# A change to a kernel

A Trainium2 kernel in Tile. Each change is traced through the code before it is run; then its result is given, and at the end why.

## The inputs

From the reference program:

~~~python
kernel_name = 'mk_flamingo_gated_d2_seqx_r4_202b23'
~~~

The reference program's inputs, by name, type and shape:

~~~text
x: float32 [16, 256, 256]
ctx_1024: float32 [16, 77, 256]
fside_BxSxS2_0: float32 [16, 256, 77]
mask_BxSxS2_ik1: int32 [16, 256, 77]
g_xattn: float32 [2]
g_ffn: float32 [2]
L0_xattn_ln1_g: float32 [256]
L0_xattn_ln1_b: float32 [256]
L0_xattn_ln2_g: float32 [256]
L0_xattn_ln2_b: float32 [256]
L0_xattn_Wq: float32 [256, 1024]
L0_xattn_Wkv: float32 [256, 2048]
L0_xattn_Wo: float32 [1024, 256]
L0_ffn_router_w: float32 [8, 256]
L0_ffn_expert_weights: float32 [8, 256, 256]
L1_xattn_wq_k: float32 [256, 256]
L1_xattn_wq_b: float32 [256]
L1_xattn_wk_k: float32 [256, 256]
L1_xattn_wk_b: float32 [256]
L1_xattn_wv_k: float32 [256, 256]
L1_xattn_wv_b: float32 [256]
L1_xattn_wo_k: float32 [256, 256]
L1_xattn_wo_b: float32 [256]
L1_ffn_Wq: float32 [256, 512]
L1_ffn_Wk: float32 [256, 512]
L1_ffn_Wv: float32 [256, 512]
L1_ffn_Wqa: float32 [256, 64]
L1_ffn_Wqb: float32 [64, 512]
L1_ffn_Wka: float32 [256, 64]
L1_ffn_Wkb: float32 [64, 512]
L1_ffn_Wg1a: float32 [256, 16]
L1_ffn_Wg1b: float32 [16, 512]
L1_ffn_bg1: float32 [512]
L1_ffn_Wg2a: float32 [256, 16]
L1_ffn_Wg2b: float32 [16, 512]
L1_ffn_bg2: float32 [512]
L1_ffn_We: float32 [256, 4]
L1_ffn_Wga: float32 [256, 64]
L1_ffn_Wgb: float32 [64, 512]
L1_ffn_norm_w: float32 [64]
L1_ffn_Wo: float32 [512, 256]
~~~

## The kernel

This version passes the check below. Parts that the changes do not touch are left out, as marked.

~~~python
from contextlib import ExitStack
import numpy as np
import concourse.bass as bass
import concourse.tile as tile
from concourse import mybir
from concourse._compat import with_exitstack
from concourse.masks import make_identity
F32 = mybir.dt.float32
I32 = mybir.dt.int32
AF = mybir.ActivationFunctionType
ALU = mybir.AluOpType
AX = mybir.AxisListType
PSUM = bass.MemoryType.PSUM
P = 128
B, S, D = 16, 256, 256
# ... lines 16 to 26 left out
    def __init__(self, tc, engine, tied=True):
        self.tc, self.engine, self.tied = tc, engine, tied
# ... lines 29 to 33 left out
def flamingo_kernel(tc: tile.TileContext, t, out):
    nc = tc.nc
    with tc.tile_pool(name="flag", bufs=1) as fp:
        check = {n: fp.tile(shape, F32, tag=n, name=n) for n, shape in (
            ("esum", [P, 2 * S]), ("rsum", [P, S]), ("most", [P, 2 * B]), ("uneven", [P, B]),
            ("gates", [P, 2 * B]), ("second", [P, 16]), ("logs", [P, 2 * B]),
# ... lines 40 to 48 left out
def layers(ctx: ExitStack, tc: tile.TileContext, t, out, check):
# ... lines 50 to 63 left out
    def load_w(name, rows, cols, pool=cp):
        w = pool.tile([P, rows // P, cols], F32, tag=name, name=name)
        src = t[name].rearrange("(k p) f -> p k f", p=P)
        step = min(rows // P, max(1, (1 << 20) // (P * cols * 4)))
        for k in range(0, rows // P, step):
            nc.sync.dma_start(out=w[:, k:k + step, :], in_=src[:, k:k + step, :])
# ... lines 70 to 112 left out
        before, offs = (ws1.tile(shape, F32, tag=n, name=n) for n, shape in (
            ("before", [P, 5, 32]), ("offs", [P, 2, 2, 8])))
# ... lines 115 to 123 left out
    ident = const("ident", [P, P])
    make_identity(nc, ident)
# ... lines 126 to 139 left out
    def layernorm(dst, src, p, n):
# ... lines 141 to 143 left out
        for i in range(n):
            dve3.bn_stats(bst[:p, i, :], src[:, i, :])
            dve3.bn_aggr(mv[:p, i, :], bst[:p, i, :])
        rsqrt_eps(rstd[:p, :n], mv[:p, :n, 1], 1.0, n, p)
        for i in range(n):
            dve3.tensor_scalar(dst[:, i, :], src[:, i, :], mv[:p, i, 0:1], rstd[:p, i:i + 1],
                                    ALU.subtract, ALU.mult)
    def moments(src, p=P, n=2, by_act=False):
# ... lines 152 to 154 left out
        for i in range(n):
            dve.bn_stats(bst[:p, i, :], src[:, i, :])
# ... lines 157 to 168 left out
    def normed(dst, src, mv, rs, p=P, n=2):
        for i in range(n):
            act.activation(dst[:, i, :], src[:, i, :], AF.Identity, bias=rs[:p, 1, i:i + 1],
# ... lines 172 to 177 left out
    def softmax_last(pool, tag, src, shape):
        a = shape[1]
        mx = st.tile([P, a], F32, tag=tag + "mx", name=tag + "mx")
        dve3.tensor_reduce(mx, src, AX.X, ALU.max)
        e = pool.tile(shape, F32, tag=tag, name=tag)
        dve3.tensor_tensor(e, src, bc(mx, shape, 2), ALU.subtract)
# ... lines 184 to 200 left out
    NK, KC = S + S2, 111
    def stage0():
        with ExitStack() as sx:
# ... lines 204 to 208 left out
            def bank(name):
                return pss.tile([P, 512], F32, tag="ps", name=name)
# ... lines 211 to 218 left out
            def keys_values(b):
                kvT[b] = w2.tile([P, 2, NK], F32, tag="kvT", name="kvT")
                for k in range(2):
                    ps = bank("tr")
                    for i in range(2):
                        nc.tensor.transpose(ps[:, i * P:(i + 1) * P], xn[b][:, i, k * P:(k + 1) * P], ident)
                    nc.tensor.transpose(ps[:, S:NK], cn[b][:, 0, k * P:(k + 1) * P], ident[:S2, :S2])
# ... lines 226 to 269 left out
            def values(b, m, i, p, den):
# ... lines 271 to 273 left out
                for j in range(2):
                    ps = bank("pT")
                    for c in range(3):
                        nc.tensor.transpose(ps[:KC, c * P:(c + 1) * P], p[:, j, c * KC:(c + 1) * KC], ident)
                    src = ps[:KC, :3 * P].rearrange("p (c q) -> p c q", c=3)
                    if j == 0:
                        nc.scalar.copy(pT[:, j], src)
                    else:
                        nc.vector.tensor_copy(pT[:, j], src)
# ... lines 283 to 291 left out
            def project(b):
                for i in range(2):
                    oT = w2.tile([P, 8, P], F32, tag="oT", name="oT")
                    for h in range(2):
                        ps = bank("oT")
                        for m in range(4):
                            nc.tensor.transpose(ps[:, m * P:(m + 1) * P],
                                                o[b][:, i, (4 * h + m) * P:(4 * h + m + 1) * P], ident)
# ... lines 300 to 325 left out
    class Route:
# ... lines 327 to 335 left out
        def norm(self, b):
            self.xn[b] = ws1.tile([P, 2, D], F32, tag=f"rxn{b % 2}", name="rxn")
            normed(self.xn[b], xs[b], *self.mv.pop(b))
        def turn(self, b, bank, portion=None):
# ... lines 340 to 347 left out
            for k in range(2):
                for i in range(2):
                    pe.transpose(ps[:, (2 * k + i) * P:(2 * k + i + 1) * P], xn[:, i, k * P:(k + 1) * P], ident)
            act.copy(xnT, ps.rearrange("p (k s) -> p k s", k=2))
        def logits(self, b, bank):
            ps, xnT = bank("rt"), self.xnT.pop(b)
# ... lines 354 to 362 left out
        def exps(self, b):
            z = self.ps.pop(b)[:, :, :8]
# ... lines 365 to 385 left out
        def weigh(self, b):
            (h1, h2), (m2, den) = self.hs[b], self.m2.pop(b)
# ... lines 388 to 404 left out
        def weighted(self, b):
            if b < 0:
                return []
            w, add, xn = self.e.pop(b), self.add.pop(b), self.xn.pop(b)
# ... lines 409 to 423 left out
        def place(self, b):
            (_, h1, h2), ps, count = self.hs.pop(b), self.ps.pop(b), check["rows"][:, b // 8]
            base = st.tile([P, 2, 2, 8], F32, tag="base", name="base")
            at = st.tile([P, 2, 2, 2, 8], F32, tag="at", name="at")
            row = st.tile([P, 2, 2, 2], F32, tag="row", name="row")
# ... lines 429 to 443 left out
        def next_gather(self):
            if not self.gathers:
                return
            b, i, k = self.gathers.pop(0)
# ... lines 448 to 463 left out
    def stage0_fast():
        with ExitStack() as sx:
# ... lines 466 to 469 left out
                return pairs.tile([P, 2, 512], F32, tag="ps", name=name)
            def bank(name):
                return pair(name)[:, 0, :]
# ... lines 473 to 486 left out
            def normed_y(b):
                y[b] = w1.tile([P, 2, D], F32, tag="y", name="y")
                normed(y[b], xs[b], *mvs.pop((b, "x")))
            def normed_all(b):
                xn[b] = w1.tile([P, 2, D], F32, tag="xn", name="xn")
                normed(xn[b], y.pop(b), *mvs.pop((b, "y")))
                if b in c_new:
                    n = c_count(c_new[b])
                    cn[b] = w1.tile([P, 1, D], F32, tag="cn", name="cn")
                    normed(cn[b][:n], cs[b][:n].unsqueeze(1), *mvs.pop((b, "c")), n, 1)
            def turn(b):
# ... lines 498 to 501 left out
                for k in range(2):
                    ps = both[:, k, :]
                    for i in range(2):
                        pe.transpose(ps[:, i * P:(i + 1) * P], xn[b][:, i, k * P:(k + 1) * P], ident)
                    if n:
                        pe.transpose(ps[:, S:S + n], cn[b][:n, 0, k * P:(k + 1) * P], ident[:n, :n])
# ... lines 508 to 528 left out
            def all_values(b, turns=lambda *a: None, between=()):
# ... lines 530 to 546 left out
                for c in range(2):
# ... lines 548 to 552 left out
                    if between:
                        between.pop(0)()
# ... lines 555 to 569 left out
            def scores(b, g):
                x_qk = qk.pop((b, g))
# ... lines 572 to 639 left out
            def warm(src, n):
                ps = bank("warm")
                for _ in range(n):
                    pe.matmul(ps[:, :D], ones, src, start=True, stop=True)
# ... lines 644 to 714 left out
            return pss.tile([P, 512], F32, tag="ps", name=name)
# ... lines 716 to 722 left out
    def w3_load(name, shape, src=None):
        x = c3(name, shape)
        src = t[src or name]
        weights.append((x, src if len(src.shape) == len(shape) else src.rearrange("(k p) f -> p k f", p=P)))
# ... lines 727 to 735 left out
    def load_weights(n):
        for x, src in weights[:n]:
            nc.sync.dma_start(out=x, in_=src)
# ... lines 739 to 741 left out
    def normed_T(pool, bank, xn):
        xnT = pool.tile([P, 2, S], F32, tag="xnT", name="xnT")
        ps = bank("tr")
        for k in range(2):
            for i in range(2):
                nc.tensor.transpose(ps[:, (2 * k + i) * P:(2 * k + i + 1) * P], xn[:, i, k * P:(k + 1) * P], ident)
        nc.scalar.copy(xnT, ps.rearrange("p (k s) -> p k s", k=2))
        return xnT
    def stage1():
        with ExitStack() as sx:
# ... lines 752 to 754 left out
            def bank(name):
                return pss.tile([P, 512], F32, tag="ps", name=name)
            def route(b):
# ... lines 758 to 760 left out
                ps = bank("rt")
# ... lines 762 to 805 left out
    def stage2():
        with ExitStack() as sx:
# ... lines 808 to 811 left out
            def bank(name):
                return pss.tile([P, 512], F32, tag="ps", name=name)
            def prepare(b):
# ... lines 815 to 825 left out
                for k in range(2):
                    nc.tensor.transpose(ps[:, k * S2:(k + 1) * S2], cs[b][:, k * P:(k + 1) * P], ident[:S2, :S2])
# ... lines 828 to 873 left out
            def values(b, i, pg, den, v):
                pT = w2.tile([S2, 16, P], F32, tag="pT", name="pT")
                for g in range(4):
                    ps = bank("pT")
                    for j in range(4):
                        nc.tensor.transpose(ps[:S2, j * P:(j + 1) * P], pg[:, 4 * g + j, :], ident)
                    src = ps[:S2, :].rearrange("p (j q) -> p j q", j=4)
                    if g == 3:
                        nc.vector.tensor_copy(pT[:, 4 * g:4 * g + 4, :], src)
                    else:
                        nc.scalar.copy(pT[:, 4 * g:4 * g + 4, :], src)
# ... lines 885 to 893 left out
                for k in range(2):
                    nc.tensor.transpose(ps[:, k * P:(k + 1) * P], o[:, k * P:(k + 1) * P], ident)
# ... lines 896 to 915 left out
    def stage1_fast(keep, prep, bank):
        with ExitStack() as sx:
# ... lines 918 to 923 left out
                return psx.tile([P, 512], F32, tag="ps", name=name)
# ... lines 925 to 935 left out
            def mask(b):
                mk = mks.pop(b)
# ... lines 938 to 974 left out
            def turned(u):
                x, _, e, lo, hi = place_of(u)
                ps = own_bank("xT")
                for i in range(lo, hi):
                    for k in range(2):
                        pe.transpose(ps[:, (2 * (i - lo) + k) * P:(2 * (i - lo) + k + 1) * P],
                                     xin[x][:, i, k * P:(k + 1) * P], ident)
# ... lines 982 to 984 left out
            def expert(u):
                x, half, e, lo, hi = place_of(u)
                ps, xt = own_bank("ex"), xT.pop(u)
# ... lines 988 to 997 left out
            last = B - 1
            half = 8 * per
            def weighted():
                for x in route.weighted(last):
                    x()
            weighted = []
            def weigh_rows(n):
                if n == 0:
                    weighted.extend(route.weighted(last))
                weighted[n]()
            steps = {0: [(route.ranks, last - 1, bank)], 1: [(route.place, last - 1), (route.stats, last)],
                     3: [(route.norm, last)], 5: [(route.turn, last, bank)], 6: [(route.logits, last, bank)],
                     7: [(route.exps, last)], 8: [(route.choose, last)], 9: [(route.weigh, last)],
                     10: [(route.ranks, last, bank), (weigh_rows, 0)], 11: [(weigh_rows, 1), (route.place, last)],
# ... lines 1012 to 1015 left out
            for n in range(4):
                steps.setdefault(2 + n, []).append((route.scatter, last - 1, n))
                steps.setdefault(13 + n, []).append((route.scatter, last, n))
# ... lines 1019 to 1044 left out
    class Prepare:
# ... lines 1046 to 1054 left out
        def norm(self, b):
            self.xn[b] = self.pool.tile([P, 2, D], F32, tag="xn", name="xn")
            normed(self.xn[b], xs[b], *self.mv.pop(b))
# ... lines 1058 to 1062 left out
        def turn(self, b):
            x, ps = self.xn.pop(b), self.bank("tr")
            xnT = self.xnT[b] = self.pool.tile([P, 2, S], F32, tag="xnT", name="xnT")
            for k in range(2):
                for i in range(2):
                    pe.transpose(ps[:, (2 * k + i) * P:(2 * k + i + 1) * P], x[:, i, k * P:(k + 1) * P], ident)
            act.copy(xnT, ps.rearrange("p (k s) -> p k s", k=2))
        def queries(self, b):
            xnT, ps = self.xnT.pop(b), self.bank("q")
# ... lines 1072 to 1078 left out
    def stage2_fast(prep, bank, begin):
        with ExitStack() as sx:
# ... lines 1081 to 1091 left out
            def scores(b, c):
# ... lines 1093 to 1101 left out
                if c == 0:
                    gpx[b] = bank("gpx")
                    act.copy(gpx[b][:S2, :S], gps.pop(b))
# ... lines 1105 to 1109 left out
            def values(b, c):
# ... lines 1111 to 1114 left out
                for lo, x in ((0, pgs.pop((b, c))), (S, es.pop((b, c)))):
# ... lines 1116 to 1124 left out
            def outputs(b, c):
                ps, rd = ods.pop((b, c))
# ... lines 1127 to 1130 left out
            def project(b):
                ps, x = bank("proj"), oT.pop(b)
# ... lines 1133 to 1176 left out
    def stage3():
        with ExitStack() as sx:
# ... lines 1179 to 1181 left out
            def bank(name):
                return pss.tile([P, 512], F32, tag="ps", name=name)
            def tokens(i):
                return slice(i * P, (i + 1) * P)
            def prepare(b):
# ... lines 1187 to 1189 left out
                low = w2.tile([P, 2, S], F32, tag="low", name="low")
                for c in range(2):
                    ps = bank("low")
# ... lines 1193 to 1195 left out
                    if c == 0:
                        nc.vector.tensor_copy(low[:, c, :], ps[:, :S])
                    else:
                        nc.vector.tensor_scalar(low[:, c, :], ps[:, :S], vec[:, V_ONE:V_ONE + 1], None, ALU.add)
                ps = bank("rt")
                for i in range(2):
                    for k in range(2):
                        nc.tensor.matmul(ps[:, 4 * i:4 * i + 4], xnT[:, k, tokens(i)], we3[:, k, :],
# ... lines 1204 to 1210 left out
                for i in range(2):
                    nc.tensor.transpose(ps[:4, i * P:(i + 1) * P], hot[:, i, :], ident)
                    nc.tensor.transpose(ps[:4, (2 + i) * P:(3 + i) * P], rw[:, i, :], ident)
# ... lines 1214 to 1216 left out
                for i in range(2):
                    nc.tensor.matmul(same[:, tokens(i)], hT[:, 0, tokens(i)], hT[:, 0, tokens(i)],
# ... lines 1219 to 1232 left out
                for i in range(2):
                    ps = bank("v")
                    for k in range(2):
                        nc.tensor.matmul(ps, xnT[:, k, tokens(i)], wv3[:, k, :], start=k == 0, stop=k == 1)
                    nc.scalar.copy(v[:, i, :], ps)
                    ps = bank("k2")
                    nc.tensor.matmul(ps, low[64:P, 0, tokens(i)], lbk[64:P, :], start=True, stop=True)
# ... lines 1240 to 1251 left out
                    for n, (lo, hi) in enumerate(((64, 81), (96, 113), (0, 64))):
                        ps = bank("z")
                        nc.tensor.matmul(ps, low[lo:hi, 1, tokens(i)], lbg[lo:hi, :], start=True, stop=True)
# ... lines 1255 to 1264 left out
                return b, xnT, low, em, am, v, k2, gk, gw, o
            def factors(m, n, xnT, low, em, k2, gk):
# ... lines 1267 to 1273 left out
                else:
                    for i in range(2):
                        nc.tensor.transpose(kq[:, tokens(i)], k2[:, i, cols], ident)
                    nc.tensor.matmul(kq[:, S:], lbk[:64, cols], low[:64, 0, :], start=True, stop=True)
# ... lines 1278 to 1321 left out
            def finish(b, gw, o):
# ... lines 1323 to 1332 left out
                for i in range(2):
                    ps = bank("oT")
                    for m in range(4):
                        nc.tensor.transpose(ps[:, m * P:(m + 1) * P], o[:, i, m * P:(m + 1) * P], ident)
# ... lines 1337 to 1346 left out
            for u in range(B):
                b, xnT, low, em, am, v, k2, gk, gw, o = ahead
                ready, done = None, []
                for m in range(4):
                    for n in range(2):
                        f = factors(m, n, xnT, low, em, k2, gk)
                        if ready is not None:
                            done.append(products(*ready, am))
                        ready = f
                        if len(done) == 2:
                            values(m - 1, *done, v, o)
                            done = []
                    if m == 0 and ended is not None:
                        finish(*ended)
                    if m == 1 and b + 1 < B:
                        ahead = prepare(b + 1)
                done.append(products(*ready, am))
                values(3, *done, v, o)
                ended = b, gw, o
            finish(*ended)
    def stage3_fast(early_bank):
        with ExitStack() as sx:
            w0 = w1 = sx.enter_context(tc.tile_pool(name="f3w0", bufs=1, side="right", reuse_waits="tile"))
            pss = None
            def of(b):
                return w1 if b % 2 else w0
            def bank(name):
                return pss.tile([P, 512], F32, tag="ps", name=name) if pss else early_bank(name)
            def tokens(i):
                return slice(i * P, (i + 1) * P)
            def matmul(*a, **k):
                tc.keep_in_program_order(nc.tensor.matmul(*a, **k))
            def transpose(*a):
                tc.keep_in_program_order(nc.tensor.transpose(*a))
            halves = w1.tile([P, P], F32, tag="halves", name="halves")
            nc.sync.dma_start(out=halves, in_=t["halves"])
            lbg2 = w1.tile([P, 512], F32, tag="lbg2", name="lbg2")
            nc.sync.dma_start(out=lbg2[:64], in_=t["lbg"][64:P, :])
            nc.sync.dma_start(out=lbg2[64:], in_=t["lbg"][:64, :])
            low2 = w1.tile([64, P], F32, tag="low2", name="low2")
            wo = w1.tile([P, 4, D], F32, tag="wo", name="wo")
            hots = [w1.tile([P, 2, 4], F32, tag=f"hot{n}", name=f"hot{n}") for n in range(2)]
            xn, xnT, low, lg, hT, em, am, lowd = {}, {}, {}, {}, {}, {}, {}, {}
            v, gw, u_, oT = {}, {}, {}, {}
            mvs = {}
            def bias(b):
                pool.tensor_tensor(xs[b], xs[b], bc(gbo, [P, 2, D], 1), ALU.add)
            def stats(b):
                mvs[b] = moments(xs[b])
            def norm(b):
                x = xn[b] = w0.tile([P, 2, D], F32, tag="xn", name="xn")
                mv, rs = mvs.pop(b)
                for i in range(2):
                    dve.tensor_scalar(x[:, i, :], xs[b][:, i, :], mv[:, i, 0:1], rs[:, 0, i:i + 1],
                                      ALU.subtract, ALU.mult)
            def norm_ahead(b):
                xn[b] = w0.tile([P, 2, D], F32, tag="xn", name="xn")
                every = "p i (k d) -> p i k d"
                normed(xn[b].rearrange("p k (i d) -> p i k d", i=2), xs[b].rearrange(every, k=2), *mvs.pop(b))
            def turn(b):
                xnT[b] = of(b).tile([P, 2, S], F32, tag="xnT", name="xnT")
                ps = bank("tr")
                for k in range(2):
                    for i in range(2):
                        transpose(ps[:, (2 * k + i) * P:(2 * k + i + 1) * P], xn[b][:, i, k * P:(k + 1) * P], ident)
                act3.copy(xnT[b], ps.rearrange("p (k s) -> p k s", k=2))
            def turn_ahead(b):
                xnT[b] = of(b).tile([P, 2, S], F32, tag="xnT", name="xnT")
                y = w1.tile([P, 4, P], F32, tag="turned", name="turned")
                dve3.transpose(y.rearrange("p x d -> p (x d)"), xn[b].rearrange("p k d -> p (k d)"))
                to = xnT[b].rearrange("p k (i s) -> p (k i) s", i=2)
                for q in range(0, P, 32):
                    for r in range(0, P, 32):
                        nc.sync.dma_start(out=to[r:r + 32, :, q:q + 32], in_=y[q:q + 32, :, r:r + 32])
            def lows(b):
                low[b] = of(b).tile([P, 2, S], F32, tag="low", name="low")
                ps = bank("low")
                for c in range(2):
                    for k in range(2):
                        matmul(ps[:, c * S:(c + 1) * S], la[:, k, c * P:(c + 1) * P], xnT[b][:, k, :],
                                         start=k == 0, stop=k == 1)
                dve3.tensor_copy(low[b][:, 0, :], ps[:, :S])
                dve3.tensor_scalar(low[b][:, 1, :], ps[:, S:], vec[:, V_ONE:V_ONE + 1], None, ALU.add)
                lowd[b] = of(b).tile([P, S], F32, tag="lowd", name="lowd")
                nc.sync.dma_start(out=lowd[b][64:], in_=low[b][:64, 1, :])
                if b > 0:
                    for r in range(0, 64, 32):
# ... lines 1434 to 1449 stand in the diff
                dve.reciprocal(den, den)
            def route(b):
                e, shape = e_.pop(b), [P, 2, 4]
                dve.tensor_tensor(e, e, bc(den_.pop(b), shape, 2), ALU.mult)
                m, q, c = (st.tile(x, F32, tag=n, name=n) for n, x in (("em", [P, 2]), ("eq", shape), ("ec", [P, 2])))
                dve.tensor_reduce(m, e, AX.X, ALU.max)
                first = bc(prio[:, 4:], shape, 1)
                dve.tensor_tensor(q, e, bc(m, shape, 2), ALU.is_equal)
                dve.tensor_tensor(q, q, first, ALU.mult)
                dve.tensor_reduce(c, q, AX.X, ALU.max)
                dve.tensor_tensor(q, q, bc(c, shape, 2), ALU.is_equal)
                dve.tensor_tensor(hots[b % 2], q, e, ALU.mult)
            def gates(b, i):
                if i == 0:
                    lg[b] = of(b).tile([P, 2, 2, 512], F32, tag="lg", name="lg")
                for n, (lo, hi) in enumerate(((64, 81), (96, 113))):
                    ps = bank("z")
                    matmul(ps, low[b][lo:hi, 1, tokens(i)], lbg[lo:hi, :], start=True, stop=True)
                    act3.activation(lg[b][:, i, n, :], ps, AF.Exp, scale=-1.0)
            def all_gates(b):
                lg[b] = of(b).tile([P, 2, 2, 512], F32, tag="lg", name="lg")
                two = psa.tile([P, 2, 512], F32, tag="sc", name="sc")
                one = [bank("z"), bank("z")]
                for i in range(2):
                    for n, (lo, hi) in enumerate(((0, 17), (32, 49))):
                        x, w = (low2[lo:hi, :], lbg2[lo:hi, :]) if i else (low[b][64 + lo:64 + hi, 1, tokens(0)],
                                                                         lbg[64 + lo:64 + hi, :])
                        matmul(two[:, n, :] if i else one[n], x, w, start=True, stop=True)
                act3.activation(lg[b][:, 0, 0, :], one[0], AF.Exp, scale=-1.0)
                act3.activation(lg[b][:, 1], two, AF.Exp, scale=-1.0)
                z_[b, "z"] = one[1]
            def gates_end(b):
                act3.activation(lg[b][:, 0, 1, :], z_.pop((b, "z")), AF.Exp, scale=-1.0)
            def gate_logs(b, i):
                act3.activation(lg[b][:, i], lg[b][:, i], AF.Ln, bias=1.0)
            def steepest(b, i):
                dve3.tensor_reduce(check["gates"][:, 2 * b + i:2 * b + i + 1],
                                        lg[b][:, i].rearrange("p n f -> p (n f)"), AX.X, ALU.max)
            def turn_hot(b):
                ps = bank("hT")
                for i in range(2):
                    transpose(ps[:4, tokens(i)], hots[b % 2][:, i, :], ident)
                z_[b, "hot"] = ps
            def turned_hot(b):
                hT[b] = of(b).tile([4, S], F32, tag="hT", name="hT")
                dve3.tensor_copy(hT[b], z_.pop((b, "hot"))[:4, :S])
            def pairs(b):
                x, both = hT.pop(b), bank("both")
                matmul(both[:, 0:S], x[:, :P], x, start=True, stop=True)
                matmul(both[:, S:3 * P], x[:, P:], x[:, P:], start=True, stop=True)
                em[b] = of(b).tile([P, 2, P], F32, tag="em", name="em")
                dve3.scalar_tensor_tensor(em[b], both.rearrange("p (i s) -> p i s", i=2)[:, :, :P], 0.0, dmask,
                                          ALU.is_gt, ALU.mult)
                am[b] = of(b).tile([P, 384], F32, tag="am", name="am")
                dve3.tensor_tensor(am[b], both[:, :384], amask, ALU.mult)
            def vals(b):
                v[b] = of(b).tile([P, 2, 512], F32, tag="v", name="v")
                for i in range(2):
                    ps = bank("v")
                    for k in range(2):
                        matmul(ps, xnT[b][:, k, tokens(i)], wv3[:, k, :], start=k == 0, stop=k == 1)
                    act3.copy(v[b][:, i, :], ps)
            def outgates(b):
                gw[b] = w2.tile([P, 4, S], F32, tag="gw", name="gw")
                two = [bank("zg"), bank("zg")]
                for i in range(2):
                    for h, (w, x) in enumerate(((lbg[0:64], low[b][0:64, 1, :]), (lbg2[64:], lowd[b][64:]))):
                        m = 2 * i + h
                        matmul(two[h][:, i * S:(i + 1) * S], w[:, m * P:(m + 1) * P], x, start=True, stop=True)
                for h, ps in enumerate(two):
                    e, zs = (w2.tile([P, 512], F32, tag=n, name=n) for n in ("eg", "zs"))
                    act3.activation(e, ps, AF.Exp, scale=-1.0)
                    act3.copy(zs, ps)
                    z_[b, h] = zs, e
            def outgates_end(b, h):
                zs, e = z_.pop((b, h))
                act3.activation(e, e, AF.Ln, bias=1.0)
                act3.activation(e, e, AF.Exp, scale=-1.0)
                pool3.tensor_tensor(gw[b][:, h::2, :], *(x.rearrange("p (m s) -> p m s", m=2) for x in (zs, e)), ALU.mult)
            def place(p):
                b, m = p // 4, p % 4
                return b, m, slice(m * P, (m + 1) * P)
            ee, kq, gq, gz, e2, fq, fk, rd, at, o = {}, {}, {}, {}, {}, {}, {}, {}, {}, {}
            def keys_queries(p):
                b, m, cols = place(p)
                kq[p] = psu.tile([P, 512], F32, tag="kq", name="kq")
                for w, lo in ((wk3, 0), (wq3, S)):
                    for k in range(2):
                        matmul(kq[p][:, lo:lo + S], w[:, k, cols], xnT[b][:, k, :],
                                         start=k == 0, stop=k == 1)
            def decays(p):
                b, m, cols = place(p)
                gq[p] = psu.tile([P, 512], F32, tag="gq", name="gq")
                gz[p] = psu.tile([P, 512], F32, tag="gz", name="gz")
                for n, (ps, mask) in enumerate(((gq[p], dmask), (gz[p], em[b]))):
                    for i in range(2):
                        matmul(ps[:, tokens(i)], lg[b][:, i, n, cols], mask[:, i, :], start=True, stop=True)
                    ee[p, n] = w2.tile([P, 2, S], F32, tag=f"ee{n}", name=f"ee{n}")
                    act3.activation(ee[p, n][:, 0, :], ps[:, :S], AF.Exp)
                    act3.activation(ee[p, n][:, 1, :], ps[:, :S], AF.Exp, scale=-1.0)
            def second(p):
                b, m, cols = place(p)
                matmul(gq[p][:, S:], lbk[:64, cols], low[b][:64, 0, :], start=True, stop=True)
                if b + (m > 0) < B:
                    keys_ahead(*((b + 1, m - 1) if m else (b, 3)), gz[p][:, S:])
                gz.pop(p)
            def keys_ahead(b, m, ps):
                if b not in e2:
                    e2[b] = w2.tile([P, 4, S], F32, tag="e2", name="e2")
                matmul(ps, lbk[64:P, m * P:(m + 1) * P], low[b][64:P, 0, :], start=True, stop=True)
                act3.activation(e2[b][:, m, :], ps, AF.Exp)
            def shares(b):
                ps = bank("den")
                x = e2[b].rearrange("p m (i q t) -> p (m i) q t", i=2, q=4)
                for q in range(4):
                    matmul(ps[32 * q:32 * q + 32, :S], halves[:, 48:80], x[:, :, q, :], start=True, stop=True)
                z_[b, "den"] = ps
            def shares_end(b):
                ps = z_.pop((b, "den"))
                den = w2.tile([P, 8, 32], F32, tag="dens", name="dens")
                dve3.transpose(den.rearrange("p x j -> p (x j)"), ps[:, :S])
                rd[b] = st.tile([P, 8, 2], F32, tag="kden", name="kden")
                flat = rd[b].rearrange("p x j -> p (x j)")
                most = check["second"].rearrange("p (x j) -> p x j", j=2)
                dve3.tensor_tensor(most, most, den[:, :, 0::16], ALU.max)
                dve3.reciprocal(rd[b], den[:, :, 0::16])
                pool3.tensor_tensor(check["rsum"][:, :16], check["rsum"][:, :16], flat, ALU.add)
            def factors(p):
                fk[p, 0] = w2.tile([P, 2, S], F32, tag="f0", name="f0")
                dve3.tensor_tensor(fk[p, 0], kq.pop(p).rearrange("p (w s) -> p w s", w=2), ee.pop((p, 0)),
                                        ALU.mult)
                fq[p, 0] = fk[p, 0][:, 1, :]
                fk[p, 0] = fk[p, 0][:, 0, :]
            def factors_second(p):
                e = ee.pop((p, 1))
                fk[p, 1] = w2.tile([P, S], F32, tag="k1", name="k1")
                b, m, _ = place(p)
                pool3.tensor_tensor(fk[p, 1], e2[b][:, m, :], e[:, 0, :], ALU.mult)
                fq[p, 1] = w2.tile([P, S], F32, tag="q1", name="q1")
                dve3.tensor_tensor(fq[p, 1], gq.pop(p)[:, S:], e[:, 1, :], ALU.mult)
            def products(p, n):
# ... lines 1591 to 1596 stand in the diff
                        matmul(ps[:, j, lo + i * P:hi + i * P], k[r, tokens(i)], q[r, lo:hi],
                                         start=True, stop=True)
                z_[p, n, "sc"] = ps
            def masked(p, n):
                b, m, cols = place(p)
                ps = z_.pop((p, n, "sc"))
                a = w2.tile([P, 2, 384], F32, tag=f"at{n}", name=f"at{n}")
                if n == 0:
                    at[p] = a
                    dve3.tensor_tensor(a, ps[:, :, :384], bc(amask, [P, 2, 384], 1), ALU.mult)
                else:
                    r = rd[b][:, 2 * m:2 * m + 2, :]
                    for lo, hi, i in ((0, S, 0), (S, 3 * P, 1)):
                        for j in range(2):
                            dve3.scalar_tensor_tensor(a[:, j, lo:hi], ps[:, j, lo:hi], r[:, i, j:j + 1],
                                                           am[b][:, lo:hi], ALU.mult, ALU.mult)
                    if p == last - 1:
                        at[p] = a
                        return
                    pool3.tensor_tensor(at[p], at[p], a, ALU.add)
            def values(p, first=True, end=True):
                b, m, cols = place(p)
                if m % 2 == 0:
                    o[b, m // 2] = psu.tile([P, 512], F32, tag="o", name="o")
                ps, a = o[b, m // 2], at[p] if not end else at.pop(p)
                base = m % 2 * S
                for i, (lo, hi, to) in enumerate(((0, S, base), (S, 3 * P, base + P))):
                    for j in range(2):
                        h = slice((2 * m + j) * 64, (2 * m + j + 1) * 64)
                        matmul(ps[64 * j:64 * j + 64, to:base + S], v[b][:, i, h], a[:, j, lo:hi],
                                         start=first and i == 0, stop=end and i == 1)
            sq = {}
            def squares(b, mp):
                if mp == 0:
                    u_[b] = w2.tile([P, 4, S], F32, tag="u", name="u")
                    oT[b] = u_[b]
                ps = o.pop((b, mp))
                sq[b, mp] = w2.tile([P, 512], F32, tag="sq", name="sq")
                act3.activation(sq[b, mp], ps, AF.Square)
                z_[b, mp, "o"] = ps
            def gated(b, mp):
                ps = z_.pop((b, mp, "o"))
                dve3.tensor_tensor(u_[b][:, 2 * mp:2 * mp + 2, :].rearrange("p m s -> p (m s)"), ps,
                                        gw[b][:, 2 * mp:2 * mp + 2, :].rearrange("p m s -> p (m s)"), ALU.mult)
            def scaled(b, mp, by=pool3, beside=()):
                ps = bank("ms")
                matmul(ps, halves, sq.pop((b, mp)), start=True, stop=True)
                for x in beside:
                    x()
                r = w2.tile([P, 512], F32, tag="r", name="r")
                act3.activation(r, ps, AF.Ln, bias=eps, scale=1.0 / 64,
                                     accum_out=check["logs"][:, 2 * b + mp:2 * b + mp + 1])
                act3.activation(r, r, AF.Exp, scale=-0.5)
                by.tensor_tensor(oT[b][:, 2 * mp:2 * mp + 2, :].rearrange("p m s -> p (m s)"),
                                        u_[b][:, 2 * mp:2 * mp + 2, :].rearrange("p m s -> p (m s)"), r, ALU.mult)
            def project(b):
                ps = bank("proj")
                for i in range(2):
                    for m in range(4):
                        matmul(ps[:, i * D:(i + 1) * D], oT[b][:, m, tokens(i)], wo[:, m, :],
                                         start=m == 0, stop=m == 3)
                dve3.scalar_tensor_tensor(xs[b], ps.rearrange("p (i d) -> p i d", i=2), gate[:, 3:4], xs[b],
                                               ALU.mult, ALU.add)
                nc.sync.dma_start(out=out[b].rearrange("(c p) d -> p c d", p=P), in_=xs[b])
            pp = {}
            def project_part(b, i, h):
                if h == 0:
                    pp[i] = psu.tile([P, 512], F32, tag=("kq", "gq")[i], name=("kq", "gq")[i])
                for m in (2 * h, 2 * h + 1):
                    matmul(pp[i][:, :D], oT[b][:, m, tokens(i)], wo[:, m, :], start=m == 0, stop=m == 3)
                if h == 1:
                    dve3.scalar_tensor_tensor(xs[b][:, i, :], pp[i][:, :D], gate[:, 3:4], xs[b][:, i, :],
                                              ALU.mult, ALU.add)
                    nc.sync.dma_start(out=out[b, tokens(i)], in_=xs[b][:, i, :])
            def warm():
                ps = bank("warm")
                for _ in range(2):
                    matmul(ps, ones, v[B - 1][:, 0, :], start=True, stop=True)
            start = {2: [(turn_hot, 1)]}
            copies = {2: [(turned_hot, 1)]}
            middle = {0: [(lows, 1)], 1: [(all_gates, 1)], 2: [(pairs, 1)], 3: [(scaled, 0, 0)]}
            rest = {0: [(bias, 2)], 1: [(route, 1), (stats, 2)], 2: [(turn_ahead, 2), (steepest, 1, 0)], 3: [(steepest, 1, 1)]}
            late = {1: [(scaled, -1, 1)], 2: [(project, -1)], 3: [(vals, 1)]}
            behind_mask = {0: [(route_logits, 1)]}
            by_rows = {0: [(outgates, 0)], 1: [(gates_end, 1)]}
            logs = {0: [(route_sums, 1), (outgates_end, 0, 0)], 1: [(norm_ahead, 2), (outgates_end, 0, 1), (gate_logs, 1, 0)], 2: [(gate_logs, 1, 1)]}
            def run(steps, p):
                for f, d, *a in steps.get(p % 4, ()):
                    if 0 <= p // 4 + d < B:
                        f(p // 4 + d, *a)
            for x in free:
# ... lines 1688 to 1694 stand in the diff
                yield
            psu = sx.enter_context(tc.tile_pool(name="f3psu", bufs=1, space=PSUM, side="right", reuse_waits="tile"))
            keys_queries(0)
            for f, *a in ((turn_hot, 0), (turned_hot, 0), (stats, 1), (pairs, 0), (norm, 1), (steepest, 0, 0),
                          (steepest, 0, 1)):
                f(*a)
            yield
            w1 = sx.enter_context(tc.tile_pool(name="f3w1", bufs=1, reuse_waits="tile"))
            w2 = sx.enter_context(tc.tile_pool(name="f3w2", bufs=2, reuse_waits="tile"))
            psa = sx.enter_context(tc.tile_pool(name="f3psa", bufs=1, space=PSUM, reuse_waits="tile"))
            pss = sx.enter_context(tc.tile_pool(name="f3ps", bufs=2, space=PSUM, reuse_waits="tile"))
            last = 4 * B
            decays(0)
            for m in range(0, 3, 2):
                ps = bank("k2")
                for n in range(m, min(m + 2, 3)):
                    keys_ahead(0, n, ps[:, n % 2 * S:n % 2 * S + S])
            second(0)
            factors(0)
            factors_second(0)
            dve3.tensor_scalar(wo, wo3, vec[:, V_NW:V_NW + 1], None, ALU.mult)
            def summed(p):
                values(p - 1)
                if p % 2 == 0:
                    squares((p - 1) // 4, (p - 1) % 4 // 2)
            for p in range(last):
                if p == 0:
                    turn(1)
                run(start, p)
                if p % 4 == 0:
                    shares(p // 4)
                if 0 < p:
                    masked(p - 1, 1)
                run(copies, p)
                if p % 4 == 0:
                    shares_end(p // 4)
                if 1 < p and p % 2 == 1:
                    gated((p - 2) // 4, (p - 2) % 4 // 2)
                if p + 1 < last:
                    keys_queries(p + 1)
                run(middle, p)
                run(rest, p)
                if p + 1 < last:
                    decays(p + 1)
                run(late, p)
                products(p, 0)
                masked(p, 0)
                run(behind_mask, p)
# ... lines 1743 to 1749 stand in the diff
                    second(p + 1)
                    factors_second(p + 1)
                run(logs, p)
                products(p, 1)
                if 0 < p and not inside:
                    summed(p)
            b, p = B - 1, last - 1
            values(p, end=False)
            masked(p, 1)
            project_part(b, 0, 0)
            values(p, first=False)
            ends = Verdict()
            ends.part("esum", "most", "uneven", "second", "rows")
            squares(b, 1)
            gated(b, 1)
            ends.part("rsum", "gates", "rsum2", "rsum0")
            scaled(b, 1, dve3, [lambda: project_part(b, 1, 0), warm])
            for i in range(2):
                project_part(b, i, 1)
            ends.part("logs")
            ends.end(bank("verdict"))
    class Verdict:
        bounds = {"esum": E_MOST, "rsum": R_MOST, "most": E_MOST, "uneven": 0.5, "second": E_MOST, "logs": E_MOST,
                  "gates": G_MOST, "rows": ROWS + 0.5, "rsum2": R_MOST, "rsum0": R_MOST}
        def __init__(self):
            self.r, self.n = st.tile([P, 10], F32, tag="vr", name="vr"), 0
        def part(self, *names):
            for name in names:
                r = self.r[:, self.n:self.n + 1]
                dve.tensor_reduce(r, check[name], AX.XY if name == "rows" else AX.X, ALU.max)
                dve.tensor_scalar(r, r, self.bounds[name], None, ALU.is_lt)
                self.n += 1
        def end(self, ps):
            r = self.r
            assert self.n == len(self.bounds)
            dve.tensor_reduce(r[:, 0:1], r, AX.X, ALU.min)
            dve.tensor_scalar(r[:, 0:1], r[:, 0:1], 0.0, None, ALU.is_equal)
            pe.matmul(ps[0:1, 0:1], r[:, 0:1], ones[:, 0:1], start=True, stop=True)
            dve.tensor_copy(check["bad"], ps[0:1, 0:1])
    if fast:
        with tc.tile_pool(name="ctx_side", bufs=1) as keep, tc.tile_pool(name="f12w2", bufs=2) as keep2:
            prep = Prepare(keep, keep2, shared_bank)
            stage1_fast(keep, prep, shared_bank)
            s1.close()
            last_stage = stage3_fast(shared_bank)
            next(last_stage)
            stage2_fast(prep, shared_bank, last_stage)
            next(last_stage)
        s_banks.close()
        for _ in last_stage:
            pass
    else:
        stage1()
        s1.close()
        stage2()
        s12.close()
        stage3()
def _arrays(i):
    f = {k: np.asarray(v) for k, v in i.items()}
    z = np.zeros
    def cols(v):
        return v.reshape(-1, P).T
    one = z((P, 1), np.float32)
    one[[80, 112]] = 1.0
    vec = np.concatenate(
        [cols(f["L0_xattn_ln1_g"]), cols(f["L0_xattn_ln1_b"]), cols(f["L0_xattn_ln2_g"]), cols(f["L0_xattn_ln2_b"]),
         cols(f["L1_xattn_wq_b"]), cols(f["L1_xattn_wk_b"]),
         np.concatenate([f["L1_ffn_norm_w"]] * 2)[:, None], one,
         np.broadcast_to(np.stack([f["g_xattn"][0], f["g_ffn"][0], f["g_xattn"][1], f["g_ffn"][1]]), (P, 4))], axis=1)
    la = np.concatenate([f["L1_ffn_Wqa"], f["L1_ffn_Wka"], f["L1_ffn_Wga"], f["L1_ffn_Wg1a"], z((D, 1), np.float32),
                         f["L1_ffn_We"], z((D, 11), np.float32), f["L1_ffn_Wg2a"], z((D, 16), np.float32)], axis=1)
    lbk = np.concatenate([f["L1_ffn_Wqb"], f["L1_ffn_Wkb"]], axis=0)
    lbg = np.concatenate([f["L1_ffn_Wgb"], f["L1_ffn_Wg1b"], f["L1_ffn_bg1"][None], z((15, 512), np.float32),
                          f["L1_ffn_Wg2b"], f["L1_ffn_bg2"][None], z((15, 512), np.float32)], axis=0)
    r = np.arange(P)
    s, u, h = r[:, None], r[None, :], r[None, :64]
    chunk = (s // 64 == u // 64) & (s <= u)
    rest = (s > h) & (s < 64)
    dmask = np.stack([np.concatenate([chunk, rest, s > u], axis=1),
                      np.concatenate([chunk, rest, s <= u], axis=1)], axis=1)
# ... lines 1830 to 1866 left out
~~~

## The check

Each version is built for the chip and then run in the instruction-level simulator with its race detector on. The run must end, and the outputs must be finite and agree with the reference within bounds. A version can fail by a data race, a semaphore race, a deadlock, NaN or inf, wrong values, a read of memory that it has not written, or a refusal by the build. The simulator fills memory that was never written with NaN and refuses most reads of bytes that still belong to an earlier tile. Tile gives a tile its slot at its first write; tiles of one tag take their slots in the order in which the code first writes them, while other ready work may be reordered; a deadlock over slots is found when the kernel is built.

## Change 1, to the kernel above

~~~diff
--- before.py
+++ after.py
@@ -1434,16 +1434,21 @@
                         dve3.tensor_scalar(low2[r:r + 32, :], ps[64 + r:96 + r, S + P:],
                                            vec[64 + r:96 + r, V_ONE:V_ONE + 1], None, ALU.add)
             e_, den_, z_ = {}, {}, {}
+            def route_rows(b, ps):
+                for i in range(2):
+                    transpose(ps[:, 64 * i:64 * i + 64], low[b][64:P, 1, tokens(i)], ident[64:P, 64:P])
+                z_["rt"] = ps
             def route_logits(b):
-                ps = bank("rt")
-                for i in range(2):
-                    transpose(ps[:, 64 * i:64 * i + 64], low[b][64:P, 1, tokens(i)], ident[64:P, 64:P])
-                src = ps[:, :P].rearrange("p (i e) -> p i e", i=2)[:, :, 17:21]
+                ps = z_.pop("rt")
+                src = ps.rearrange("p (i e) -> p i e", i=2)[:, :, 17:21]
                 mx = st.tile([P, 2], F32, tag="emx", name="emx")
                 dve.tensor_reduce(mx, src, AX.X, ALU.max)
                 e = e_[b] = st.tile([P, 2, 4], F32, tag="e", name="e")
                 dve.tensor_tensor(e, src, bc(mx, [P, 2, 4], 2), ALU.subtract)
                 act.activation(e, e, AF.Exp)
+            def route_first(b):
+                route_rows(b, bank("rt")[:, :P])
+                route_logits(b)
             def route_sums(b):
                 den = den_[b] = st.tile([P, 2], F32, tag="eden", name="eden")
                 dve.tensor_reduce(den, e_[b], AX.X, ALU.add)
@@ -1591,6 +1596,8 @@
                 b, m, cols = place(p)
                 q, k = fq.pop((p, n)), fk.pop((p, n))
                 ps = psa.tile([P, 2, 512], F32, tag="sc", name="sc")
+                if n == 0 and m == 0 and b + 1 < B:
+                    route_rows(b + 1, ps[:, 0, 384:])
                 for lo, hi, i in ((0, S, 0), (P, S, 1)):
                     for j in range(2):
                         r = slice(64 * j, 64 * j + 64)
@@ -1688,7 +1695,7 @@
                 x.tied = True
             yield
             for group in (((bias, 0), (stats, 0)), ((norm, 0),), ((turn, 0),), ((lows, 0),), ((gates, 0, 0),),
-                          ((gate_logs, 0, 0), (route_logits, 0)), ((route_sums, 0), (gates, 0, 1)),
+                          ((gate_logs, 0, 0), (route_first, 0)), ((route_sums, 0), (gates, 0, 1)),
                           ((route, 0), (vals, 0), (gate_logs, 0, 1), (bias, 1))):
                 for f, *a in group:
                     f(*a)
@@ -1743,7 +1750,7 @@
                 if p + 1 < last:
                     factors(p + 1)
                 run(by_rows, p)
-                inside = p % 4 in (1, 2) and p + 1 < last
+                inside = p % 4 > 0 and p + 1 < last
                 if inside:
                     summed(p)
                 if p + 1 < last:
~~~

### Trace

1. The hunks, in order.
- Hunk 1: `route_logits` is split. New `route_rows(b, ps)` holds the two transposes and stores `z_["rt"] = ps`. `route_logits` pops it and reads `ps` without the `[:, :P]` slice. New `route_first` joins the two on `bank("rt")[:, :P]`.
- Hunk 2: in `products`, for `n == 0 and m == 0 and b + 1 < B`, the transposes for `b + 1` write `ps[:, 0, 384:]` of the tile of tag "sc" in pool `psa` (`bufs=1`, shape `[P, 2, 512]`, two banks).
- Hunk 3: the prologue calls `route_first` for batch 0 in place of `route_logits`.
- Hunk 4: `inside` now also holds for `p % 4 == 3`, so `summed(p)` moves ahead of `second(p + 1)`, `run(logs, p)` and `products(p, 1)`. It touches tags "o" (psu) and "sq" (w2), and reads `at` and `v`.

2. Shapes in hunk 1. `bank("rt")[:, :P]` is `[128, 128]`, and `ps[:, 0, 384:]` is `[128, 128]` as well. The transposes write columns 0:64 and 64:128 of it from a `[64, 128]` input, the same output shape as before. `rearrange("p (i e) -> p i e", i=2)` gives e = 64, so `17:21` reads relative columns 17:21 and 81:85, both written. In the "sc" tile these are columns 401:405 and 465:469 of bank 0. The readers are `dve.tensor_reduce` and `dve.tensor_tensor`, the latter with one PSUM input (`src`) and `mx` in SBUF, which is legal. Hunk 3 emits the same instructions as before for batch 0.

3. Is `z_["rt"]` set before each pop? `behind_mask = {0: [(route_logits, 1)]}` runs at `p % 4 == 0` when `p // 4 + 1 < B`. `products(p, 0)` sets it when `m == 0` and `b + 1 < B`, the same condition. At p = 0 it is set and popped for batch 1, at p = 28 for batch 8, at p = 56 for batch 15. At p = 60 neither happens. The loop order is `products(p, 0)`, `masked(p, 0)`, `run(behind_mask, p)`, so set precedes pop.

4. Is `low[b + 1]` written by then? `middle = {0: [(lows, 1)], ...}` runs earlier in the same trip, before `products(p, 0)`. `dve3.tensor_scalar(low[b][:, 1, :], ...)` writes the rows the transposes read.

5. Do the score matmuls overwrite columns 384:512? The output is `ps[:, j, lo + i * P:hi + i * P]`. For `(0, S, 0)` it is 0:256, and for `(P, S, 1)` it is 256:384. Nothing reaches 384. The matmuls use `start=True`. The Trainium skill, "PSUM — Partial Sum Buffer", states that such a matmul clears the written bits of the whole bank but not the data, and that unwritten bytes stay readable by VectorE. Every write in this tile is a single-shot overwrite, with no open accumulation group, so the logits survive. `masked(p, 0)` reads `ps[:, :, :384]` only.

6. Slot of "sc". With one slot, the tile of `products(p, 0)` is now released after `masked(p, 0)` and the two reads in `route_logits`. All three are written before the next "sc" tile, that of `products(p, 1)`, and they depend only on `mx`, `e` in pool `st` and on the transposes. No cycle forms. Removing `bank("rt")` shifts the rotation of "ps" (`bufs=2`) at `p % 4 == 0`: "den" is drained by `shares_end`, "low" inside `lows`, "zg" twice inside `outgates`. At `p % 4 == 1` `one[0]` is drained in `all_gates`, and `one[1]` by `gates_end` in `by_rows`, with `scaled` taking the other slot between them. Two slots still suffice.

7. Which row tiles write which bank of "sc"? In the passing code `r = slice(64 * j, 64 * j + 64)` and the output is `ps[:, j, ...]`. Bank 0 gets only operands on partitions 0:64, and bank 1 only operands on partitions 64:128. The same separation appears in `outgates` (`two[h]`) and in `all_gates`. The Trainium skill, "TensorE: Matmul & The Clock Gate", states that the row position of a tile comes from the start partition of the operands, that a transpose is a matmul, and that matmuls in distinct row groups run concurrently while starting in order.

8. The new writes in PE order at p = 0, batch 1:
- T0: `low[1][64:P, 1, tokens(0)]`, `ident[64:P, 64:P]`, rows 64:128, into bank 0, columns 384:448, partitions 0:128.
- T1: rows 64:128, bank 0, columns 448:512.
- M0: j = 0, `k[0:64, ...]`, `q[0:64, ...]`, rows 0:64, bank 0, columns 0:256, partitions 0:128.
- M1: j = 1, rows 64:128, bank 1.

T1 and M0 are neighbours on PE. Both have 64 rows, they lie in different row tiles, and they write the same bank in all four quadrants.

9. Does anything order T1 and M0? They share no bytes, and M0's operands `fq`, `fk` come from `factors`, which does not depend on the transposes. `tc.keep_in_program_order` fixes the issue order only. Tile serialises same-bank pairs of two engines, but two TensorE instructions get queue order alone, which does not cover different row tiles. The Trainium skill, "PSUM — Partial Sum Buffer", states that different row tiles cannot access one bank at the same time, that software must synchronise them, and that such a pair raises the collision error even at disjoint columns. No semaphore wait stands between T1 and M0. Before the change the transposes had their own `bank("rt")`. The conflict recurs at p = 0, 4, ..., 56.

10. Hunk 4. `summed(p)` at `p % 4 == 3` calls `values(p - 1)` with m = 2, which opens a new "o" tile (one slot). The previous "o" tile is last read by `gated((p - 2) // 4, 0)`, earlier in the same trip, so the slot frees. `at[p - 1]` was completed by `masked(p - 1, 1)` at the top of the trip. `squares` is not called, as p is odd. At p = 3 and p = 31 `summed` runs inside. At p = 63 `p + 1 < last` is false, so it runs at the end as before. Each p > 0 still gets one call. The bank of the "o" tile has no writer but `values`. This hunk only reorders PE work between different tiles.

11. Weighing. Shapes, dictionary order, slots and data survival all close in steps 2 to 6 and 10. The open fault is step 9: a transpose from row tile 64:128 followed directly by a matmul from row tile 0:64 into bank 0 of "sc", with no wait on any schedule. It is first met at p = 0. The forecast is a PSUM bank conflict, counted as a data race.

Verdict before the run: it fails with a data race (chance of passing: 22 in 100).

### Result

The version failed with a data race.

~~~text
PsumBankConflict: PSUM bank conflict (core 0): PE WRITE(sc_11478) and the earlier PE WRITE(sc_11478) both use PSUM bank 0, partitions 0-31, and nothing orders them: the earlier instruction is PE instruction #5187 and engine PE is only synchronized with PE instructions through #5181. PSUM collision: two Tensor Engine matmuls from different row tiles (stationary operands at SBUF partitions 64 and 0, tiling mode 64x128) write the same PSUM bank quadrant (partitions 0-127 and 0-127) without ordering. The PE array runs different row tiles of one tiling mode concurrently; on trn2 this is NRT error 1004 (PSUM_COLLISION) at 4 or more fp32 columns per matmul and silently wrong sums at 1-2 columns.
Prior Instruction I-11480 :  PE Matmult out=[dt.float32@sc_11478_set+448:[[1024, 128], [1, 64]]] in=[dt.float32@ident_172_set+8256:[[128, 64], [1, 64]], dt.float32@low_11453_set+33152:[[512, 64], [1, 128]]] start_tensor_calc=True stop_tensor_calc=True is_transpose=True tile_size=(64, 128) tile_position=(64, 0) 
Current Instruction I-11481 :  PE Matmult out=[dt.float32@sc_11478_set:[[1024, 128], [1, 256]]] in=[dt.float32@f0_11423_set+256:[[512, 64], [1, 256]], dt.float32@f0_11423_set:[[512, 64], [1, 128]]] start_tensor_calc=True stop_tensor_calc=True tile_size=(64, 128) tile_position=(0, 0) 
~~~

## Trying a fix

Steps 8 and 9 found it: prior I-11480 is T1, at row position 64 and offset 448, and current I-11481 is M0, at row position 0, both in bank 0 of `sc_11478`. The repair must give `route_rows` the bank that only row tile 64 writes, bank 1.

~~~diff
--- before.py
+++ after.py
@@ -1598,5 +1598,5 @@
                 ps = psa.tile([P, 2, 512], F32, tag="sc", name="sc")
                 if n == 0 and m == 0 and b + 1 < B:
-                    route_rows(b + 1, ps[:, 0, 384:])
+                    route_rows(b + 1, ps[:, 1, 384:])
                 for lo, hi, i in ((0, S, 0), (P, S, 1)):
                     for j in range(2):
~~~

Bank 1 then gets T0, T1 and the j = 1 matmuls, all from row tile 64, where queue order is enough; bank 0 keeps only row tile 0. Scores of j = 1 end at column 384, so the logits survive their `start=True`. The tile and its slot do not change. The remaining risk is a fault hidden behind the first, in the rotation of "ps" or in hunk 4, which step 10 found sound. A pass is likely. Chance of passing: 88 in 100.

The patched version passed the check.

The run confirms that bank 1 removes the reported conflict; it does not prove hunk 4 alone, and the patched version was not run on a chip. The patch cures the fault and adds no wait, since the transposes now share a row tile with the `j = 1` matmuls. "only row tile 64 writes" holds within `products`: `all_gates` writes bank 1 of another "sc" tile from rows 32:49. The "must" of the try is too strong: a bank of their own, as in the earlier kernel, would also keep the row tiles apart. No part of the change is given up.

## Why change 1 failed

The rule that decides the case is in the PSUM page that step 9 cites: software must synchronise writes from different row tiles of one tiling mode into one bank and quadrant. In the earlier kernel the transposes wrote their own `bank("rt")`, and each bank of a `products` tile took matmuls from one row tile.

A run on a chip would likely fail too: that page measures error 1004 at 4 or more fp32 columns, and these write 64 and 256 (not run on a chip).

The trace in hindsight. The forecast was right. Steps 8 and 9 decided it.

Step 1 overstates hunk 4: at `p % 4 == 3` p is odd, so `squares` is not called and tag "sq" is not touched, as step 10 says. Step 9 goes past the page in one phrase: the page names disjoint columns for pairs of two engines, and for row tiles only the shared bank and quadrant; the message shows the conflict at disjoint columns.

The message agrees with step 9's reading of `keep_in_program_order`, whose behaviour is not printed. Step 6 says too much where it lets all three readers depend only on `mx`, `e` and the transposes: `masked(p, 0)` also waits for the score matmuls and for its own tile in `w2`, and the two reads in `route_logits`, in bank 0, also depend on the score matmuls into that bank. Its finding that no cycle forms is not touched by this. Step 6 rests on the unprinted engine wrappers. The patched version keeps the longer life of the "sc" slot, the shifted "ps" rotation and the moved `summed(p)`, so its pass supports steps 6 and 10, and step 5 for bank 1 in place of bank 0, in the simulator only. The message does not name the trip, so "first met at p = 0" is likely, and it reports no later trip.

To carry over. When a transpose or matmul is moved into spare columns of a PSUM tile that other matmuls write, compare the operands' start partitions per bank. Writes of one tiling mode from different row tiles that would meet in one bank and quadrant need different banks or quadrants, operands in one row tile, or a wait or an explicit drain between them, since disjoint columns and PE program order do not protect them.
